# A change to a kernel

A Trainium2 kernel in raw Bass. Each change is traced through the code before it is run; then its result is given, and at the end why.

## The kernel

This version passes the check below. Parts that the changes do not touch are left out, as marked.

~~~python
import concourse.bass as bass
from concourse import mybir
from contextlib import ExitStack
FP32 = mybir.dt.float32
BF16 = mybir.dt.bfloat16
I32 = mybir.dt.int32
ALU = mybir.AluOpType
ACT = mybir.ActivationFunctionType
AXX = mybir.AxisListType.X
P = 128
D = 128
J = 8
CHUNK = P * J
W = J * D
HALF = W // 2
GROUP = 2 * P
HEADS = 4
HD = D // HEADS
HS = HD + 1
SUMS = HEADS * HS
# ... lines 21 to 26 stand in the diff
        return
    eng.wait_ge(sem, value)
class Chain:
    def __init__(self, eng, sem):
        self.eng, self.sem, self.base, self.k = eng, sem, 0, 0
# ... lines 32 to 35 left out
    def after(self, ticket):
        self.eng.wait_ge(self.sem, ticket)
    def sync(self):
        self.eng.wait_ge(self.sem, self.base + self.k)
    def enter(self, i, start, per):
        self.fixed = self.base + self.k
        self.base, self.k, self.start, self.per = i * per + (self.fixed - start * per), 0, start, per
    def leave(self, count):
        assert self.k == self.per, f"this loop's body marks {self.k}"
# ... lines 45 to 56 stand in the diff
    N = x.shape[0]
    E = src.shape[0]
    DE = edge_attr.shape[1]
    CHUNKS = -(-N // CHUNK)
    TAIL_P = (N - (CHUNKS - 1) * CHUNK) // J
    PAIRS = CHUNKS // 2
    NPAD = CHUNKS * CHUNK
    EDGE_COLS = -(-E // (4 * P)) * 4
    FULL_P = E // EDGE_COLS
    REM = E - FULL_P * EDGE_COLS
    GROUPS = EDGE_COLS // 2
# ... lines 68 to 74 stand in the diff
    def dram(name, cols):
        return nc.dram_tensor(name, (NPAD, cols), FP32, kind="Internal").ap()
    h_t, agg1, agg2 = dram("h", D), dram("agg1", D), dram("agg2", D)
    z2_t = nc.dram_tensor("z2_t", (CHUNKS, P, W), FP32, kind="Internal").ap()
    x1n_t, x2_t, x3_t = dram("x1n", D), dram("x2", D), dram("x3", D)
    state_t = dram("state", STATE)
    def chunked(table, rows=P):
        return table.rearrange("(m p j) f -> m p (j f)", p=P, j=J)
    def at(view, m, rows=P):
# ... lines 84 to 86 left out
    def node_rows(table, m, rows=P):
        if isinstance(m, int):
            v = table[m * CHUNK:m * CHUNK + rows * J, :]
            return v.rearrange("(p j) f -> p (j f)", j=J)
        body = table[0:(CHUNKS - 1) * CHUNK, :].rearrange("(m p j) f -> m p (j f)", p=P, j=J)
        return body[bass.ds(m, 1), :, :].rearrange("a p f -> (a p) f")
    def rows_of(m):
        return TAIL_P if isinstance(m, int) and m == CHUNKS - 1 else P
    with ctx:
# ... lines 96 to 102 left out
        WLT = [sb(f"WLT{n}", [P, D]) for n in range(3)]
# ... lines 104 to 106 left out
        keys = sb("keys", [P, 2 * EDGE_COLS])
        index = sb("index", [P, GROUPS, 4, 2], I32)
        lo_digit = sb("lo_digit", [P, EDGE_COLS])
        hi_digit = sb("hi_digit", [P, EDGE_COLS])
# ... lines 111 to 116 left out
        prepare(nc, locals())
        degrees_and_first_sum(nc, locals())
# ... lines 119 to 125 stand in the diff
        attention(nc, locals())
        last_layer_out(nc, locals())
class Turns:
    def __init__(self, eng, name):
        self.eng = eng
        self.count = eng.alloc_register(name)
        eng.reg_mov(self.count, 1)
    def wait(self, sem, t):
        self.eng.wait_ge(sem, t + 1 if isinstance(t, int) else self.count)
        self.eng.reg_add(self.count, self.count, 1)
# ... lines 136 to 145 left out
    def sb(self, name, shape, dt=FP32):
        return self.ctx.enter_context(self.nc.sbuf_tensor(f"{self.tag}_{name}", shape, dt))
    def ps(self, name, shape, dt=FP32):
        return self.ctx.enter_context(self.nc.psum_tensor(f"{self.tag}_{name}", shape, dt))
    def sem(self, name):
        self.sems.append(self.nc.alloc_semaphore(f"{self.tag}_{name}"))
        return self.sems[-1]
    def block(self):
        return self.ctx.enter_context(self.nc.Block())
def prepare(nc, g):
    N, E, DE = g["N"], g["E"], g["DE"]
    EC, GROUPS, FULL_P, REM, CHUNKS = g["EDGE_COLS"], g["GROUPS"], g["FULL_P"], g["REM"], g["CHUNKS"]
    keys, index, ident = g["keys"], g["index"], g["ident"]
    with Scope(nc, "prep") as sc:
# ... lines 160 to 163 left out
        xb = [sc.sb(f"xb{s}", [P, W]) for s in range(2)]
        hb = [sc.sb(f"hb{s}", [P, W]) for s in range(2)]
# ... lines 166 to 168 left out
        spare = sc.sb("spare", [P, 2 * GROUPS, 2])
# ... lines 170 to 182 left out
        raw_ready, consts_ready, pool_step = (sc.sem(n) for n in ("raw_ready", "consts_ready", "pool_step"))
        dve_step, wt_ready, keyb_ready, rows_ready, marked = (
            sc.sem(n) for n in ("dve_step", "wt_ready", "keyb_ready", "rows_ready", "marked"))
        block = sc.block()
        NPARAM = 16
        @block.sync
        def _(sp):
# ... lines 190 to 209 left out
            def load(i):
                for s in range(2):
# ... lines 212 to 214 left out
                    sp.dma_start(xb[s][0:r, :], g["node_rows"](g["x"], m, r)).then_inc(x_in[s], 16)
            loop_pairs(sp, g["PAIRS"], load)
        @block.scalar
        def _(act):
            h_v = g["chunked"](g["h_t"])
            act.wait_ge(scale_ready, 1)
            def scale(i):
                for s in range(2):
                    m = 2 * i + s
                    act.wait_ge(x_in[s], 16 * (i + 1))
                    wait(act, stored[s], 16 * i)
                    nc.scalar.mul(hb[s][:, :], xb[s][:, :], g["gin_scale"][:, 0:1]).then_inc(h_ready, 1)
                    act.wait_ge(h_ready, m + 1)
                    act.dma_start(g["at"](h_v, m), hb[s][:, :]).then_inc(stored[s], 16)
            loop_pairs(act, g["PAIRS"], scale)
            for s in range(2):
                act.wait_ge(stored[s], 16 * g["PAIRS"])
        @block.gpsimd
        def _(pool):
            nc.gpsimd.memset(raw[:, :, :], 0).then_inc(raw_ready, 1)
            nc.gpsimd.memset(g["ones_col"][:, :], 1.0)
            nc.gpsimd.memset(g["eps_col"][:, :], EPS)
            nc.gpsimd.memset(ident[:, :], 1.0)
            nc.gpsimd.memset(later_mask[:, :, :], 1.0)
            nc.gpsimd.memset(no_edge[:, :], float(N)).then_inc(pool_step, 1)
            pool.wait_ge(pool_step, 1)
            nc.gpsimd.affine_select(out=ident[:, :], in_=ident[:, :], compare_op=ALU.is_equal, fill=0.0,
                                    base=0, pattern=[[-1, P]], channel_multiplier=1)
            nc.gpsimd.affine_select(out=later_mask[:, :, :], in_=later_mask[:, :, :], compare_op=ALU.is_gt,
                                    fill=0.0, base=0, pattern=[[-P, 2], [1, GROUP]], channel_multiplier=-1)
            nc.gpsimd.affine_select(out=no_edge[:, :], in_=no_edge[:, :], compare_op=ALU.is_ge, fill=0.0,
                                    base=-E, pattern=[[1, EC]], channel_multiplier=EC)
            nc.gpsimd.iota(spare[:, :, :], pattern=[[0, 2 * GROUPS], [P, 2]], base=N + 1, channel_multiplier=1,
                           allow_small_or_imprecise_dtypes=True).then_inc(consts_ready, 1)
        @block.tensor
        def _(pe):
            pe.wait_ge(consts_ready, 1)
            pe.wait_ge(params_in, 16 * (NPARAM - 1))
            wide = [w1[:, 0, :], w1[:, 1, :], w2[:, 0, :], w2[:, 1, :]]
            for b, w in enumerate(wide):
                last = nc.tensor.transpose(pwt[b], w, ident[:, :])
            for n in range(2):
                last = nc.tensor.transpose(pwt[4 + n], wl[n][:, :], ident[:, :])
            last = nc.tensor.transpose(wps[:, 4, P:2 * P], wl[2][:, :], ident[:, :])
            last = nc.tensor.transpose(wps[0:DE, 5, P:2 * P], we[:, :], ident[:, :])
            last.then_inc(wt_ready, 1)
            def rows(i):
                for s in range(2):
                    q = 2 * i + s
                    pe.wait_ge(keyb_ready, q + 1)
                    wait(pe, marked, q - 1)
                    for c in range(2):
                        last = nc.tensor.matmul(key_rows[s][:, c * P:(c + 1) * P], keyb[s][:, c, :],
                                                ident[:, :], start=True, stop=True)
                    last.then_inc(rows_ready, 1)
            loop_pairs(pe, GROUPS, rows)
        @block.vector
        def _(dve):
            ch = Chain(dve, dve_step)
            dve.wait_ge(params_in, 16 * (NPARAM - 1))
            nc.vector.tensor_scalar(g["gin_scale"][:, :], g["gin_scale"][:, :], 1.0, None, ALU.add).then_inc(scale_ready, 1)
# ... lines 276 to 289 left out
            for n in range(2):
                ch.mark(nc.vector.tensor_tensor(keys[:, n * EC:(n + 1) * EC], keys[:, n * EC:(n + 1) * EC],
                                                no_edge[:, :], ALU.add))
# ... lines 293 to 303 left out
            ch.mark(nc.vector.tensor_tensor(g["hi_digit"][:, :], digit[:, 1, :], digit[:, 2, :], ALU.add))
# ... lines 305 to 309 left out
            def count(i):
                for s in range(2):
                    q = 2 * i + s
                    if s == 0 or not (isinstance(i, int) and i == GROUPS - 1):
# ... lines 314 to 322 left out
            loop_pairs(dve, GROUPS, count)
            dve.wait_ge(marked, 2 * GROUPS)
# ... lines 325 to 330 left out
            ch.mark(nc.vector.tensor_tensor(own[:, :], own[:, :], keys[:, :], ALU.add))
# ... lines 332 to 335 left out
            nc.vector.tensor_copy(index[:, :, 1, :], raw_v[:, 0, :, :])
            nc.vector.tensor_copy(index[:, :, 2, :], raw_v[:, 1, :, :])
# ... lines 338 to 343 stand in the diff
    DE, EC, GROUPS, EPAIRS = g["DE"], g["EDGE_COLS"], g["GROUPS"], g["EPAIRS"]
    FULL_P, REM, E, NCOLS = g["FULL_P"], g["REM"], g["E"], g["NCOLS"]
# ... lines 346 to 351 stand in the diff
        oi = [sc.sb(f"oi{s}", [P, 2], I32) for s in two]
        keyb = [sc.sb(f"keyb{s}", [P, 2, P]) for s in two]
# ... lines 354 to 362 left out
        p_attr = sc.ps("p_attr", [P, 512])
        p_sums = [sc.ps(f"p_sums{s}", [P, 512]) for s in two]
# ... lines 365 to 371 stand in the diff
            sc.sem(n) for n in ("attr_now_ready", "attrT_psum", "attrT_ready", "msg_psum", "attrT_used", "msg_ready"))
        summed, sums_ready, hot_ready, hot_used, ones_ready, deg_ready, sq_ready = (
            sc.sem(n) for n in ("summed", "sums_ready", "hot_ready", "hot_used", "ones_ready", "deg_ready", "sq_ready"))
        block = sc.block()
        HI2 = NCOLS - 512 if NCOLS > 512 else 0
        def last_pair(i):
            return isinstance(i, int) and i == EPAIRS - 1
        @block.sync
        def _(sp):
            sp.wait_ge(attr_zero, 1)
            ea = g["edge_attr"]
# ... lines 383 to 390 stand in the diff
                           allow_small_or_imprecise_dtypes=True).then_inc(cols_ready, 1)
            gathers, scatters = Turns(pool, sc.tag + "_gathers"), Turns(pool, sc.tag + "_scatters")
# ... lines 393 to 400 left out
            def step(i):
                for s in two:
# ... lines 403 to 406 left out
                    wait(pool, added, 32 * t)
                    scatters.wait(sums_ready, t)
                    for c in two:
                        pool.indirect_dma_start(h_t, bass.IndirectOffsetOnAxis(ap=oi[s][:, c:c + 1], axis=0),
                                                sums[s][:, c, :], None, compute_op=ALU.add).then_inc(added, 16)
            gather(0, 0)
            loop_pairs(pool, EPAIRS, step)
            pool.wait_ge(added, 32 * GROUPS)
        @block.tensor
        def _(pe):
# ... lines 417 to 436 left out
            def step(i):
                for s in two:
# ... lines 439 to 461 left out
                    last.then_inc(summed, 1)
# ... lines 463 to 466 left out
        def _(act):
# ... lines 468 to 475 left out
            def step(i):
                for s in two:
# ... lines 478 to 481 left out
                    wait(act, summed, t - 1)
                    nc.scalar.activation(flat(msg[s]), p_msg[s][:, 0:2 * D], ACT.Relu).then_inc(msg_ready, 1)
                    act.wait_ge(summed, t + 1)
                    wait(act, added, 32 * (t - 1))
                    nc.scalar.copy(sums[s][:, :, :].rearrange("p c f -> p (c f)"), p_sums[s][:, 0:2 * D]
                                   ).then_inc(sums_ready, 1)
            act.wait_ge(attr_in, 32)
# ... lines 489 to 493 left out
        def _(dve):
# ... lines 495 to 498 left out
            dve.wait_ge(cols_ready, 1)
# ... lines 500 to 508 left out
            def step(i):
                for s in two:
# ... lines 511 to 521 left out
                    wait(dve, summed, t - 1)
# ... lines 523 to 526 left out
                    wait(dve, added, 32 * (t - 1))
# ... lines 528 to 530 left out
            loop_pairs(dve, EPAIRS, step)
            dve.wait_ge(hot_used, GROUPS)
            last = nc.vector.tensor_scalar(g["deg1"][:, 0:min(NCOLS, 512)], p_deg[:, 0, 0:min(NCOLS, 512)], 1.0, None,
                                           ALU.add)
            if HI2:
                last = nc.vector.tensor_scalar(g["deg1"][:, 512:NCOLS], p_deg[:, 1, 0:HI2], 1.0, None, ALU.add)
# ... lines 537 to 539 left out
            nc.vector.reciprocal(g["norm2"][:, :], g["deg1"][:, :])
def first_norm(nc, g):
# ... lines 542 to 550 stand in the diff
        mean_z, var_z, std_z = (sc.sb(n, [P, 2]) for n in ("mean_z", "var_z", "std_z"))
        p_mom = sc.ps("p_mom", [P, 512])
        p_mean = sc.ps("p_mean", [P, 512])
        p_small = sc.ps("p_small", [P, 512])
        p_prod = sc.ps("p_prod", [P, 512])
# ... lines 556 to 562 stand in the diff
        aggv = g["chunked"](g["h_t"])
# ... lines 564 to 585 stand in the diff
            ch.mark(nc.vector.tensor_scalar(moments[:, D:D + 1], p_mean[:, 0:1], 1.0 / N, None, ALU.mult))
            dve.wait_ge(pe_step, 1)
# ... lines 588 to 593 left out
            ch.mark(nc.vector.tensor_tensor(mean_z[:, :], p_small[:, 0:2], g["b1c"][:, :], ALU.add))
# ... lines 595 to 603 left out
            ch.sync()
            ch.mark(nc.vector.tensor_tensor(g["t1"][:, :], mean_z[:, :], g["beta1c"][:, :], ALU.add))
# ... lines 606 to 613 stand in the diff
                    for j in range(J):
                        nc.tensor.matmul(p_mom[:, 0:D], hb[s][0:r, j, :], hb[s][0:r, j, :],
                                         start=first and j == 0, stop=final and j == J - 1)
# ... lines 617 to 623 stand in the diff
            nc.tensor.matmul(p_out[:, 0:D], mrow[:, :], mrow[:, :], start=True, stop=True).then_inc(pe_step, 1)
            for b in two:
# ... lines 626 to 635 left out
        def _(act):
            act.wait_ge(dve_step, 6)
            nc.scalar.activation(std_z[:, :], var_z[:, :], ACT.Sqrt, bias=g["eps_col"][:, 0:1]).then_inc(std_ready, 1)
def mlp(nc, g):
    CHUNKS, PAIRS, NPAD = g["CHUNKS"], g["PAIRS"], g["NPAD"]
    W1T, W2T, ident = g["W1T"], g["W2T"], g["ident"]
    with Scope(nc, "mlp") as sc:
        two = range(2)
        hb = [sc.sb(f"hb{s}", [P, W]) for s in two]
        hT = [sc.sb(f"hT{q}", [P, HALF]) for q in two]
        act1 = [sc.sb(f"act1{q}", [P, 2, HALF]) for q in two]
        z2 = [sc.sb(f"z2{s}", [P, W]) for s in two]
# ... lines 648 to 686 stand in the diff
                    pool.wait_ge(z2_ready, 2 * (m + 1))
                    pool.dma_start(g["at"](g["z2_t"], m), z2[s][:, :]).then_inc(stored[s], 16)
            loop_pairs(pool, PAIRS, store)
            for s in two:
                pool.wait_ge(stored[s], 16 * PAIRS)
        @block.vector
        def _(dve):
            def evacuate(i, s, q):
                u = 4 * i + 2 * s + q
                dve.wait_ge(h_used, u + 1)
# ... lines 697 to 727 left out
            loop_pairs(dve, PAIRS, step)
            count(PAIRS - 1, 1, 1)
            dve.wait_ge(z2_counted, 2 * CHUNKS)
# ... lines 731 to 735 left out
            ch.mark(nc.vector.tensor_tensor(mv[:, 0:1], mv[:, 0:1], g["b2c"][:, :], ALU.add))
# ... lines 737 to 775 left out
        def _(pe):
            def turn(i, s, q):
                u = 4 * i + 2 * s + q
                pe.wait_ge(h_in[s], 16 * (i + 1))
# ... lines 780 to 783 left out
                last.then_inc(h_used, 1)
# ... lines 785 to 818 left out
class NodeNorm:
# ... lines 820 to 834 left out
    def round(self, dve, ch, cur, prev, add_u=None, scale2=None, scale=None):
# ... lines 836 to 871 left out
        if cur:
            ch.after(counted)
            wait(dve, self.y_ready, m - 1)
            ch.mark(nc.vector.tensor_tensor(tot, st[:, :, 1], st[:, :, 4], ALU.add))
            ch.mark(nc.vector.tensor_tensor(dif, st[:, :, 1], st[:, :, 4], ALU.subtract))
            parts = ch.mark(nc.vector.tensor_tensor(m2, st[:, :, 2], st[:, :, 5], ALU.add))
# ... lines 878 to 884 left out
        if cur:
            ch.after(square)
            wait(dve, self.std_ready, m - 1)
            var = nc.vector.scalar_tensor_tensor(out=self.var[s][:, :], in0=m2, scalar=1.0 / D, in1=dif,
                                                 op0=ALU.mult, op1=ALU.add)
# ... lines 890 to 907 left out
    def apply_act(self, act, i, s):
        m = 2 * i + s
        act.wait_ge(self.scale_ready, m + 1)
        wait(act, self.stored[s], 16 * i)
        for j in range(J - ACT_ROWS, J):
            last = self.nc.scalar.activation(self.y[s][:, j, :], self.u[s][:, j, :], ACT.Identity,
                                             bias=self.shift[s][:, j:j + 1], scale=self.rstd[s][:, j:j + 1])
        last.then_inc(self.y_ready_act, 1)
    def store(self, act, i, s, where):
        m = 2 * i + s
        act.wait_ge(self.y_ready, m + 1)
# ... lines 919 to 927 stand in the diff
def flat(b):
    return b[:, :, :].rearrange("p j f -> p (j f)")
def ahead(pairs, i, s):
    return None if isinstance(i, int) and i == pairs - 1 and s == 1 else slot_step(i, s, 1)
def behind(i, s):
    if s == 1:
        return i, 0
    return None if isinstance(i, int) and i == 0 else (i - 1, 1)
def per_node(table, i, s):
    return table[:, bass.ds((2 * i + s) * J, J)]
def first_layer_out(nc, g):
    PAIRS = g["PAIRS"]
    with Scope(nc, "out1") as sc:
        two = range(2)
        xb = [sc.sb(f"xb{s}", [P, W]) for s in two]
        zb = [sc.sb(f"zb{s}", [P, W]) for s in two]
        rb = [sc.sb(f"rb{s}", [P, W]) for s in two]
        p_r = [sc.ps(f"p_r{s}", [P, W]) for s in two]
        nn = NodeNorm(nc, sc, g)
# ... lines 947 to 949 left out
        block = sc.block()
        outv = g["chunked"](g["x1n_t"])
        @block.sync
        def _(sp):
            def load(i, s):
                m = 2 * i + s
                r = g["rows_of"](m)
                wait(sp, r_ready, m - 1)
                sp.dma_start(zb[s][:, :], g["at"](g["z2_t"], m)).then_inc(z_in[s], 16)
                wait(sp, nn.u_ready, m - 1)
                sp.dma_start(xb[s][0:r, :], g["node_rows"](g["x"], m, r)).then_inc(x_in[s], 16)
            def step(i):
                for s in two:
                    if ahead(PAIRS, i, s):
                        load(*ahead(PAIRS, i, s))
            load(0, 0)
            loop_pairs(sp, PAIRS, step)
        @block.scalar
        def _(act):
            def relu(i, s):
                m = 2 * i + s
                act.wait_ge(z_in[s], 16 * (i + 1))
                wait(act, turned, m - 1)
                nc.scalar.activation(rb[s][:, :], zb[s][:, :], ACT.Relu, bias=g["t2"][:, 0:1],
# ... lines 974 to 988 stand in the diff
            def step(i):
                for s in two:
                    m = 2 * i + s
                    pe.wait_ge(r_ready, m + 1)
                    wait(pe, nn.u_ready, m - 1)
                    for j in range(J):
                        last = nc.tensor.transpose(p_r[s][:, j * D:(j + 1) * D], rb[s][:, j * P:(j + 1) * P],
                                                   g["ident"][:, :])
                    last.then_inc(turned, 1)
            loop_pairs(pe, PAIRS, step)
        @block.vector
        def _(dve):
            ch = Chain(dve, nn.step)
            def add(i, s):
                m = 2 * i + s
                dve.wait_ge(x_in[s], 16 * (i + 1))
                dve.wait_ge(turned, m + 1)
                nn.free_u(dve, m)
                nc.vector.tensor_tensor(flat(nn.u[s]), p_r[s][:, :], xb[s][:, :], ALU.add).then_inc(nn.u_ready, 1)
            def step(i):
                for s in two:
                    prev = behind(i, s)
                    nn.round(dve, ch, (i, s), prev, add_u=lambda: add(i, s),
# ... lines 1012 to 1018 stand in the diff
        two = range(2)
        gi = [sc.sb(f"gi{s}", [P, 2], I32) for s in two]
# ... lines 1021 to 1025 left out
        p_keys = [sc.ps(f"p_keys{s}", [P, 512]) for s in two]
        p_sums = [sc.ps(f"p_sums{s}", [P, 512]) for s in two]
        arrived = [sc.sem(f"arrived{s}") for s in two]
# ... lines 1029 to 1037 stand in the diff
                wait(pool, summed, t - 1)
                gathers.wait(gi_ready, t)
                for c in two:
                    pool.indirect_dma_start(rows[s][:, c, :], None, table,
                                            bass.IndirectOffsetOnAxis(ap=gi[s][:, c:c + 1], axis=0)
                                            ).then_inc(arrived[s], 16)
            def step(i):
                for s in two:
                    t = 2 * i + s
                    if ahead(EPAIRS, i, s):
                        gather(*ahead(EPAIRS, i, s))
                    pool.wait_ge(oi_ready, t + 1)
                    wait(pool, added, 32 * t)
                    scatters.wait(sums_ready, t)
                    for c in two:
                        pool.indirect_dma_start(acc, bass.IndirectOffsetOnAxis(ap=oi[s][:, c:c + 1], axis=0),
                                                sums[s][:, c, :], None, compute_op=ALU.add).then_inc(added, 16)
            gather(0, 0)
            loop_pairs(pool, EPAIRS, step)
            pool.wait_ge(added, 32 * GROUPS)
        @block.tensor
        def _(pe):
# ... lines 1060 to 1067 left out
            def step(i):
                for s in two:
                    t = 2 * i + s
                    if ahead(EPAIRS, i, s):
                        spread(*ahead(EPAIRS, i, s))
# ... lines 1073 to 1079 left out
                    last.then_inc(summed, 1)
            spread(0, 0)
            loop_pairs(pe, EPAIRS, step)
        @block.scalar
        def _(act):
            def step(i):
                for s in two:
                    t = 2 * i + s
                    act.wait_ge(summed, t + 1)
                    wait(act, added, 32 * (t - 1))
                    nc.scalar.copy(sums[s][:, :, :].rearrange("p c f -> p (c f)"), p_sums[s][:, 0:2 * D]
                                   ).then_inc(sums_ready, 1)
            loop_pairs(act, EPAIRS, step)
        @block.vector
        def _(dve):
# ... lines 1095 to 1104 left out
            def step(i):
                for s in two:
# ... lines 1107 to 1110 left out
                    wait(dve, summed, t - 1)
# ... lines 1112 to 1115 left out
                    wait(dve, added, 32 * (t - 1))
# ... lines 1117 to 1121 left out
def convolve(nc, g, tag, table, acc, result, WT):
    PAIRS = g["PAIRS"]
    first = tag == "l1"
    with Scope(nc, "conv_" + tag) as sc:
        two = range(2)
# ... lines 1127 to 1133 left out
        nn = NodeNorm(nc, sc, g)
# ... lines 1135 to 1138 left out
        block = sc.block()
        xv, av, outv = (g["chunked"](t) for t in (table, acc, result))
        @block.sync
        def _(sp):
            def load(i, s):
                m = 2 * i + s
                wait(sp, v_ready, m - 1)
                sp.dma_start(flat(xb[s]), g["at"](xv, m)).then_inc(x_in[s], 16)
                if not first:
                    wait(sp, turned, m - 1)
                sp.dma_start(flat(ab[s]), g["at"](av, m)).then_inc(a_in[s], 16)
            def step(i):
                for s in two:
                    if ahead(PAIRS, i, s):
                        load(*ahead(PAIRS, i, s))
            load(0, 0)
            loop_pairs(sp, PAIRS, step)
        @block.gpsimd
        def _(pool):
            def step(i):
                for s in two:
                    m = 2 * i + s
                    pool.wait_ge(x_in[s], 16 * (i + 1))
                    if first:
                        pool.wait_ge(a_in[s], 16 * (i + 1))
                        wait(pool, turned, m - 1)
                        nc.gpsimd.tensor_tensor(flat(gb[s]), flat(xb[s]), flat(ab[s]), ALU.add
                                                ).then_inc(g_ready, 1)
                        wait(pool, nn.u_ready, m - 1)
# ... lines 1168 to 1171 left out
                    else:
                        wait(pool, nn.u_ready, m - 1)
                        nc.gpsimd.tensor_tensor(vb[s][:, :, :], xb[s][:, :, :],
                                                g["bL2_all"][:, :].unsqueeze(1).to_broadcast([P, J, D]), ALU.add
                                                ).then_inc(v_ready, 1)
            loop_pairs(pool, PAIRS, step)
        @block.tensor
        def _(pe):
# ... lines 1180 to 1189 left out
            def step(i):
                for s in two:
                    m = 2 * i + s
                    if ahead(PAIRS, i, s):
                        turn(*ahead(PAIRS, i, s))
                    pe.wait_ge(gT_ready, m + 1)
                    wait(pe, nn.u_ready, m - 1)
# ... lines 1197 to 1201 left out
            loop_pairs(pe, PAIRS, step)
        @block.scalar
        def _(act):
            def evacuate(i, s):
                m = 2 * i + s
                act.wait_ge(turned, m + 1)
                wait(act, o_ready, m - 1)
# ... lines 1209 to 1223 stand in the diff
            ch = Chain(dve, nn.step)
            def add(i, s):
                m = 2 * i + s
                dve.wait_ge(v_ready, m + 1)
                dve.wait_ge(o_ready, m + 1)
                nn.free_u(dve, m)
                nc.vector.tensor_tensor(flat(nn.u[s]), p_o[s][:, :], flat(vb[s]), ALU.add).then_inc(nn.u_ready, 1)
            def step(i):
                for s in two:
                    prev = behind(i, s)
                    nn.round(dve, ch, (i, s), prev, add_u=lambda: add(i, s),
                             scale2=per_node(g["norm2"], i, s) if first else None,
                             scale=per_node(g["norm"], *prev) if first and prev else None)
            loop_pairs(dve, PAIRS, step, ch, 18 if first else 14)
            nn.round(dve, ch, None, (PAIRS - 1, 1), scale=per_node(g["norm"], PAIRS - 1, 1) if first else None)
def attention(nc, g):
    GROUPS, EPAIRS = g["GROUPS"], g["EPAIRS"]
    keys, index, ident, x3_t, state_t, WT = (g[n] for n in ("keys", "index", "ident", "x3_t", "state_t", "WLT"))
    WT = WT[2]
    SCALE = HD ** -0.5
    with Scope(nc, "attn") as sc:
        two = range(2)
# ... lines 1246 to 1259 left out
        old = [sc.sb(f"old{s}", [P, 2, STATE]) for s in two]
        new = [sc.sb(f"new{s}", [P, 2, STATE]) for s in two]
        drop = [sc.sb(f"drop{s}", [P, 2, 2, HEADS]) for s in two]
        keep = [sc.sb(f"keep{s}", [P, 2, 2, HEADS]) for s in two]
        part = sc.sb("part", [P, 2, SUMS])
# ... lines 1265 to 1272 left out
        names = ("gi_ready", "oi_ready", "keyb_ready", "rows_ready", "eq_ready", "turned", "endsT_ready", "ft_psum",
                 "ft_ready", "logit_ready", "logit_rows", "peak_ready", "weight_ready", "terms_ready", "summed",
                 "drop_ready", "keep_ready", "new_ready", "shift_used", "dve_step", "gap_ready")
        S = {n: sc.sem(n) for n in names}
        block = sc.block()
# ... lines 1278 to 1282 left out
        def _(pool):
# ... lines 1284 to 1312 left out
            pool.wait_ge(state_out, 32 * GROUPS)
        @block.tensor
        def _(pe):
# ... lines 1316 to 1344 left out
            def back(i, s):
# ... lines 1346 to 1354 left out
                last.then_inc(S["summed"], 1)
# ... lines 1356 to 1368 left out
        def _(act):
            def front(i, s):
# ... lines 1371 to 1376 left out
                nc.scalar.copy(flat(ft[s]), p_ft[:, :]).then_inc(S["ft_ready"], 1)
            def weigh(i, s):
                t = 2 * i + s
                act.wait_ge(S["gap_ready"], t + 1)
                wait(act, S["summed"], t - 1)
# ... lines 1382 to 1398 left out
        def _(dve):
# ... lines 1400 to 1417 left out
            def front(i, s):
                t = 2 * i + s
                dve.wait_ge(S["rows_ready"], t + 1)
                wait(dve, S["summed"], t - 1)
# ... lines 1422 to 1429 left out
                ch.mark(nc.vector.tensor_reduce(logit[s][:, :, :], heads(prod[:, :, :]), AXX, ALU.add))
                ch.mark(nc.vector.tensor_scalar(below[:, :, :], eq[s][:, :, :], 1.0, -LOWEST, ALU.subtract, ALU.mult))
# ... lines 1432 to 1436 left out
                for c in two:
                    for h in range(HEADS):
                        last = nc.vector.tensor_tensor_reduce(
                            out=shifted[:, c, h, :], in0=p_logit[:, h, :], in1=below[:, c, :], scale=1.0,
                            scalar=LOWEST, op0=ALU.add, op1=ALU.max, accum_out=peak[s][:, c, h:h + 1])
# ... lines 1442 to 1450 left out
            def join(i, s):
                t = 2 * i + s
                dve.wait_ge(state_in[s], 32 * (i + 1))
                new_max = new[s][:, :, SUMS:STATE]
                ch.mark(nc.vector.tensor_tensor(new_max, old[s][:, :, SUMS:STATE], peak[s][:, :, :], ALU.max))
                ch.sync()
                ch.mark(nc.vector.tensor_tensor(drop[s][:, 0, :, :], old[s][:, :, SUMS:STATE], new_max, ALU.subtract))
# ... lines 1458 to 1460 left out
                dve.wait_ge(S["summed"], t + 1)
                p_s = p_sums[s][:, 0:2 * SUMS].rearrange("p (c f) -> p c f", c=2)
                def kept(k):
                    return keep[s][:, k, :, :]
                ch.mark(nc.vector.tensor_tensor(heads(new[s][:, :, 0:SUMS]), heads(old[s][:, :, 0:SUMS]),
# ... lines 1466 to 1469 left out
                nc.vector.tensor_tensor(new[s][:, :, 0:SUMS], new[s][:, :, 0:SUMS], part[:, :, :], ALU.add
                                        ).then_inc(S["new_ready"], 1)
# ... lines 1472 to 1482 stand in the diff
            state_indices(0, 0)
            front(0, 0)
            loop_pairs(dve, EPAIRS, step, ch, 14)
def last_layer_out(nc, g):
    PAIRS = g["PAIRS"]
    with Scope(nc, "out4") as sc:
        two = range(2)
        xb = [sc.sb(f"xb{s}", [P, J, D]) for s in two]
        sb_ = [sc.sb(f"state{s}", [P, J, STATE]) for s in two]
# ... lines 1492 to 1494 left out
        nn = NodeNorm(nc, sc, g)
# ... lines 1496 to 1498 left out
        block = sc.block()
        xv, sv = g["chunked"](g["x3_t"]), g["chunked"](g["state_t"])
        @block.sync
        def _(sp):
            def load(i, s):
                m = 2 * i + s
                wait(sp, mean_ready, m - 1)
                sp.dma_start(flat(sb_[s]), g["at"](sv, m)).then_inc(s_in[s], 16)
                wait(sp, nn.u_ready, m - 1)
                sp.dma_start(flat(xb[s]), g["at"](xv, m)).then_inc(x_in[s], 16)
            def step(i):
                for s in two:
                    if ahead(PAIRS, i, s):
                        load(*ahead(PAIRS, i, s))
            load(0, 0)
            loop_pairs(sp, PAIRS, step)
        @block.gpsimd
        def _(pool):
            def step(i):
                for s in two:
                    m = 2 * i + s
                    pool.wait_ge(inv_ready, m + 1)
                    wait(pool, nn.u_ready, m - 1)
                    nc.gpsimd.tensor_tensor(
                        mean_ft[s][:, :, :].rearrange("p j (h f) -> p j h f", h=HEADS),
                        sb_[s][:, :, 0:SUMS].rearrange("p j (h f) -> p j h f", h=HEADS)[:, :, :, 0:HD],
                        inv[s][:, :, :].unsqueeze(3).to_broadcast([P, J, HEADS, HD]), ALU.mult
                        ).then_inc(mean_ready, 1)
            loop_pairs(pool, PAIRS, step)
        @block.scalar
# ... lines 1529 to 1540 stand in the diff
            ch = Chain(dve, nn.step)
            def invert(i, s):
                m = 2 * i + s
                dve.wait_ge(s_in[s], 16 * (i + 1))
                d = sb_[s][:, :, 0:SUMS].rearrange("p j (h f) -> p j h f", h=HEADS)[:, :, :, HD]
                ch.mark(nc.vector.scalar_tensor_tensor(out=den[:, :, :], in0=d, scalar=0.0, in1=d,
                                                       op0=ALU.is_equal, op1=ALU.add))
# ... lines 1548 to 1551 left out
            def add(i, s):
# ... lines 1553 to 1555 left out
                nn.free_u(dve, m)
                nc.vector.scalar_tensor_tensor(out=flat(nn.u[s]), in0=flat(xb[s]), scalar=2.0, in1=flat(mean_ft[s]),
                                               op0=ALU.mult, op1=ALU.add).then_inc(nn.u_ready, 1)
            def step(i):
                for s in two:
                    if ahead(PAIRS, i, s):
                        invert(*ahead(PAIRS, i, s))
                    nn.round(dve, ch, (i, s), behind(i, s), add_u=lambda: add(i, s))
            invert(0, 0)
            loop_pairs(dve, PAIRS, step, ch, 16)
            nn.round(dve, ch, None, (PAIRS - 1, 1))
# ... lines 1567 to 1586 left out
~~~

## The check

Each version is built for the chip and then run in the instruction-level simulator with its race detector on. The run must end, and the outputs must be finite and agree with the reference within bounds. A version can fail by a data race, a semaphore race, a deadlock, NaN or inf, wrong values, a read of memory that it has not written, or a refusal by the build. The simulator fills memory that was never written with NaN and refuses most reads of bytes that still belong to an earlier tile.

## Change 1, to the kernel above

~~~diff
--- before.py
+++ after.py
@@ -21,6 +21,7 @@
 STATE = SUMS + HEADS
 EPS = 1e-5
 LOWEST = -3.0e38
+UNROLL = 7
 ACT_ROWS = 4
 def wait(eng, sem, value):
     if isinstance(value, int) and value <= 0:
@@ -45,12 +46,13 @@
         self.base, self.k = self.fixed + count * self.per, 0
 def loop_pairs(eng, pairs, body, chain=None, per=0):
     body(0)
-    with eng.Fori(1, pairs - 1) as i:
+    if pairs > 2:
+        with eng.Fori(1, pairs - 1) as i:
+            if chain:
+                chain.enter(i, 1, per)
+            body(i)
         if chain:
-            chain.enter(i, 1, per)
-        body(i)
-    if chain:
-        chain.leave(pairs - 2)
+            chain.leave(pairs - 2)
     body(pairs - 1)
 def gnn_kernel(nc, x, src, dst, edge_attr, We, be, W1, b1, g1, beta1, W2, b2, g2, beta2, eps,
                WL1, WL2, bL2, WL3, out):
@@ -68,7 +70,7 @@
     EPAIRS = GROUPS // 2
     NCOLS = CHUNKS * J
     assert CHUNKS % 2 == 0 and (N - (CHUNKS - 1) * CHUNK) % J == 0 and N + GROUP < NPAD
-    assert PAIRS > 2 and EPAIRS > 2
+    assert CHUNKS % UNROLL == 0 and PAIRS > 2 and EPAIRS > 2 and GROUPS >= CHUNKS
     ctx = ExitStack()
     def sb(name, shape, dt=FP32):
         return ctx.enter_context(nc.sbuf_tensor(name, shape, dt))
@@ -119,7 +121,7 @@
         first_norm(nc, locals())
         mlp(nc, locals())
         first_layer_out(nc, locals())
-        aggregate(nc, locals(), "l1", x1n_t, agg1, EDGE_COLS, 1, 0)
+        aggregate(nc, locals(), "l1", x1n_t, agg1, EDGE_COLS, 1, 0, clear_state=True)
         convolve(nc, locals(), "l1", x1n_t, agg1, x2_t, WLT[0])
         aggregate(nc, locals(), "l2", x2_t, agg2, 0, 2, 3)
         convolve(nc, locals(), "l2", x2_t, agg2, x3_t, WLT[1])
@@ -338,6 +340,15 @@
             nc.vector.tensor_copy(index[:, :, 3, :], own_v[:, 0, :, :])
 def gathered(i, s, lag=0):
     return 32 * (i + 1 - lag)
+def clear_tables(sp, g, tables, cleared, pace, pairs):
+    def clear(i):
+        for s in range(2):
+            m = 2 * i + s
+            wait(sp, pace, m - 1)
+            for table, value in tables:
+                sp.dma_start(g["at"](g["chunked"](table), m), value).then_inc(cleared, 16)
+    loop_pairs(sp, pairs, clear)
+    sp.wait_ge(cleared, 16 * len(tables) * 2 * pairs)
 def slot_step(i, s, ahead):
     return i + (s + ahead) // 2, (s + ahead) % 2
 def degrees_and_first_sum(nc, g):
@@ -346,6 +357,7 @@
     keys, index, ident, x, h_t = g["keys"], g["index"], g["ident"], g["x"], g["h_t"]
     with Scope(nc, "l0") as sc:
         two = range(2)
+        zero = sc.sb("zero", [P, W])
         attr = sc.sb("attr", [P, EC, DE])
         columns = sc.sb("columns", [P, max(NCOLS, P)])
         gi = [sc.sb(f"gi{s}", [P, 2], I32) for s in two]
@@ -365,7 +377,8 @@
         p_msg = [sc.ps(f"p_msg{s}", [P, 512]) for s in two]
         p_deg = sc.ps("p_deg", [P, 2, 512])
         arrived = [sc.sem(f"arrived{s}") for s in two]
-        attr_in, cols_ready, attr_zero, added = (sc.sem(n) for n in ("attr_in", "cols_ready", "attr_zero", "added"))
+        attr_in, cols_ready, attr_zero, zero_ready, added, cleared = (
+            sc.sem(n) for n in ("attr_in", "cols_ready", "attr_zero", "zero_ready", "added", "cleared"))
         gi_ready, oi_ready, keyb_ready, rows_ready, eq_ready = (
             sc.sem(n) for n in ("gi_ready", "oi_ready", "keyb_ready", "rows_ready", "eq_ready"))
         attr_now_ready, attrT_psum, attrT_ready, msg_psum, attrT_used, msg_ready = (
@@ -383,8 +396,11 @@
             sp.dma_start(attr[0:FULL_P, :, :],
                          ea[0:FULL_P * EC, :].rearrange("(p k) f -> p k f", k=EC)).then_inc(attr_in, 16)
             sp.dma_start(attr[FULL_P:FULL_P + 1, 0:REM, :], ea[FULL_P * EC:E, :][None, :, :]).then_inc(attr_in, 16)
+            clear_tables(sp, g, [(g["agg1"], zero[:, :]), (g["agg2"], zero[:, :])], cleared, summed, g["PAIRS"])
         @block.gpsimd
         def _(pool):
+            nc.gpsimd.memset(zero[:, :], 0.0).then_inc(zero_ready, 1)
+            pool.wait_ge(zero_ready, 1)
             nc.gpsimd.memset(attr[96:P, :, :], 0.0).then_inc(attr_zero, 1)
             pool.wait_ge(attr_zero, 1)
             nc.gpsimd.iota(columns[:, :], pattern=[[1, max(NCOLS, P)]], base=0, channel_multiplier=0,
@@ -542,9 +558,9 @@
     N, CHUNKS, PAIRS = g["N"], g["CHUNKS"], g["PAIRS"]
     moments, W1T = g["moments"], g["W1T"]
     with Scope(nc, "bn1") as sc:
-        two = range(2)
-        hb = [sc.sb(f"hb{s}", [P, J, D]) for s in two]
-        hsum = [sc.sb(f"hsum{s}", [P, D]) for s in two]
+        two, slots = range(2), range(UNROLL)
+        hb = [sc.sb(f"hb{s}", [P, J, D]) for s in slots]
+        hsum = [sc.sb(f"hsum{s}", [P, D]) for s in slots]
         mrow = sc.sb("mrow", [1, D])
         cov = sc.sb("cov", [P, D])
         prod = sc.sb("prod", [P, 2 * D])
@@ -556,7 +572,7 @@
         p_row = sc.ps("p_row", [1, 512])
         p_out = sc.ps("p_out", [P, 512])
         p_var = sc.ps("p_var", [P, 512])
-        h_in = [sc.sem(f"h_in{s}") for s in two]
+        h_in = [sc.sem(f"h_in{s}") for s in slots]
         hsum_ready, h_used, dve_step, pe_step, std_ready = (
             sc.sem(n) for n in ("hsum_ready", "h_used", "dve_step", "pe_step", "std_ready"))
         block = sc.block()
@@ -564,22 +580,22 @@
         @block.sync
         def _(sp):
             def load(i):
-                for s in two:
-                    m = 2 * i + s
-                    wait(sp, hsum_ready, m - 1)
-                    wait(sp, h_used, m - 1)
+                for s in slots:
+                    m = UNROLL * i + s
+                    wait(sp, hsum_ready, m - UNROLL + 1)
+                    wait(sp, h_used, m - UNROLL + 1)
                     sp.dma_start(flat(hb[s]), g["at"](aggv, m)).then_inc(h_in[s], 16)
-            loop_pairs(sp, PAIRS, load)
+            loop_pairs(sp, CHUNKS // UNROLL, load)
         @block.vector
         def _(dve):
             def add(i):
-                for s in two:
-                    m = 2 * i + s
+                for s in slots:
+                    m = UNROLL * i + s
                     dve.wait_ge(h_in[s], 16 * (i + 1))
-                    wait(dve, h_used, m - 1)
+                    wait(dve, h_used, m - UNROLL + 1)
                     nc.vector.tensor_reduce(hsum[s][:, :], hb[s][:, :, :].rearrange("p j f -> p f j"), AXX, ALU.add
                                             ).then_inc(hsum_ready, 1)
-            loop_pairs(dve, PAIRS, add)
+            loop_pairs(dve, CHUNKS // UNROLL, add)
             ch = Chain(dve, dve_step)
             dve.wait_ge(h_used, CHUNKS)
             nc.vector.tensor_scalar(moments[:, 0:D], p_mom[:, 0:D], 1.0 / N, None, ALU.mult)
@@ -606,8 +622,8 @@
         @block.tensor
         def _(pe):
             def products(i):
-                for s in two:
-                    m = 2 * i + s
+                for s in slots:
+                    m = UNROLL * i + s
                     r = g["rows_of"](m)
                     pe.wait_ge(h_in[s], 16 * (i + 1))
                     first, final = isinstance(i, int) and m == 0, isinstance(i, int) and m == CHUNKS - 1
@@ -617,7 +633,7 @@
                     pe.wait_ge(hsum_ready, m + 1)
                     nc.tensor.matmul(p_mean[:, 0:1], hsum[s][0:r, :], g["ones_col"][0:r, :], start=first, stop=final
                                      ).then_inc(h_used, 1)
-            loop_pairs(pe, PAIRS, products)
+            loop_pairs(pe, CHUNKS // UNROLL, products)
             pe.wait_ge(dve_step, 1)
             nc.tensor.transpose(p_row[0:1, 0:P], moments[:, D:D + 1], g["ident"][:, :]).then_inc(pe_step, 1)
             pe.wait_ge(dve_step, 2)
@@ -648,39 +664,27 @@
         stats = sc.sb("stats", [P, 2 * CHUNKS, 6])
         mv = sc.sb("mv", [P, 2])
         std = sc.sb("std", [P, 1])
-        zero = sc.sb("zero", [P, W])
-        fresh = sc.sb("fresh", [P, J, STATE])
         p_hT = [sc.ps(f"p_hT{q}", [P, HALF]) for q in two]
         p_z1 = [sc.ps(f"p_z1{q}", [P, 2, HALF]) for q in two]
         p_z2 = [sc.ps(f"p_z2{q}", [P, HALF]) for q in two]
         h_in = [sc.sem(f"h_in{s}") for s in two]
         stored = [sc.sem(f"stored{s}") for s in two]
-        cleared, zero_ready, pool_step = (sc.sem(n) for n in ("cleared", "zero_ready", "pool_step"))
         h_used, hT_ready, z1_ready, act1_ready, z2_psum, z2_ready, z2_counted = (
             sc.sem(n) for n in ("h_used", "hT_ready", "z1_ready", "act1_ready", "z2_psum", "z2_ready",
                                 "z2_counted"))
         dve_step, std_ready = sc.sem("dve_step"), sc.sem("std_ready")
         block = sc.block()
         aggv = g["chunked"](g["h_t"])
-        cleared_tables = [(g["chunked"](g["agg1"]), zero[:, :]), (g["chunked"](g["agg2"]), zero[:, :]),
-                          (g["chunked"](g["state_t"]), fresh[:, :, :].rearrange("p j f -> p (j f)"))]
         @block.sync
         def _(sp):
-            sp.wait_ge(zero_ready, 1)
             def load(i):
                 for s in two:
                     m = 2 * i + s
                     wait(sp, h_used, 2 * (m - 1))
                     sp.dma_start(hb[s][:, :], g["at"](aggv, m)).then_inc(h_in[s], 16)
-                    for table, value in cleared_tables:
-                        sp.dma_start(g["at"](table, m), value).then_inc(cleared, 16)
             loop_pairs(sp, PAIRS, load)
-            sp.wait_ge(cleared, 16 * 3 * CHUNKS)
         @block.gpsimd
         def _(pool):
-            nc.gpsimd.memset(zero[:, :], 0.0)
-            nc.gpsimd.memset(fresh[:, :, 0:SUMS], 0.0)
-            nc.gpsimd.memset(fresh[:, :, SUMS:STATE], LOWEST).then_inc(zero_ready, 1)
             def store(i):
                 for s in two:
                     m = 2 * i + s
@@ -919,9 +923,6 @@
         act.wait_ge(self.y_ready_act, m + 1)
         rows = where.shape[0]
         act.dma_start(where, self.y[s][0:rows, :, :].rearrange("p j f -> p (j f)")).then_inc(self.stored[s], 16)
-    def out(self, act, i, s, where):
-        self.apply_act(act, i, s)
-        self.store(act, i, s, where)
     def finish(self, sp, pairs):
         for s in range(2):
             sp.wait_ge(self.stored[s], 16 * pairs)
@@ -974,15 +975,18 @@
                                      scale=g["a2"][:, 0:1]).then_inc(r_ready, 1)
             def step(i):
                 for s in two:
+                    b = behind(i, s)
+                    if b:
+                        nn.apply_act(act, *b)
                     if ahead(PAIRS, i, s):
                         relu(*ahead(PAIRS, i, s))
                     nn.root(act, i, s)
-                    if behind(i, s):
-                        b = behind(i, s)
-                        nn.out(act, *b, g["at"](outv, 2 * b[0] + b[1]))
+                    if b:
+                        nn.store(act, *b, g["at"](outv, 2 * b[0] + b[1]))
             relu(0, 0)
             loop_pairs(act, PAIRS, step)
-            nn.out(act, PAIRS - 1, 1, g["at"](outv, 2 * PAIRS - 1))
+            nn.apply_act(act, PAIRS - 1, 1)
+            nn.store(act, PAIRS - 1, 1, g["at"](outv, 2 * PAIRS - 1))
             nn.finish(act, PAIRS)
         @block.tensor
         def _(pe):
@@ -1012,7 +1016,7 @@
                              scale=per_node(g["norm"], *prev) if prev else None)
             loop_pairs(dve, PAIRS, step, ch, 16)
             nn.round(dve, ch, None, (PAIRS - 1, 1), scale=per_node(g["norm"], PAIRS - 1, 1))
-def aggregate(nc, g, tag, table, acc, key_at, gather_kind, owner_kind):
+def aggregate(nc, g, tag, table, acc, key_at, gather_kind, owner_kind, clear_state=False):
     EC, GROUPS, EPAIRS = g["EDGE_COLS"], g["GROUPS"], g["EPAIRS"]
     keys, index, ident = g["keys"], g["index"], g["ident"]
     with Scope(nc, "sum_" + tag) as sc:
@@ -1029,9 +1033,20 @@
         added, gi_ready, oi_ready, keyb_ready, rows_ready, eq_ready, summed, sums_ready = (
             sc.sem(n) for n in ("added", "gi_ready", "oi_ready", "keyb_ready", "rows_ready", "eq_ready", "summed",
                                 "sums_ready"))
+        if clear_state:
+            fresh = sc.sb("fresh", [P, J, STATE])
+            fresh_ready, cleared = sc.sem("fresh_ready"), sc.sem("cleared")
         block = sc.block()
+        if clear_state:
+            @block.sync
+            def _(sp):
+                sp.wait_ge(fresh_ready, 1)
+                clear_tables(sp, g, [(g["state_t"], flat(fresh))], cleared, summed, g["PAIRS"])
         @block.gpsimd
         def _(pool):
+            if clear_state:
+                nc.gpsimd.memset(fresh[:, :, 0:SUMS], 0.0)
+                nc.gpsimd.memset(fresh[:, :, SUMS:STATE], LOWEST).then_inc(fresh_ready, 1)
             gathers, scatters = Turns(pool, sc.tag + "_gathers"), Turns(pool, sc.tag + "_scatters")
             def gather(i, s):
                 t = 2 * i + s
@@ -1209,15 +1224,18 @@
                 nc.scalar.copy(gT[s][:, :], p_g[s][:, :]).then_inc(gT_ready, 1)
             def step(i):
                 for s in two:
+                    b = behind(i, s)
+                    if b:
+                        nn.apply_act(act, *b)
                     if ahead(PAIRS, i, s):
                         evacuate(*ahead(PAIRS, i, s))
                     nn.root(act, i, s)
-                    if behind(i, s):
-                        b = behind(i, s)
-                        nn.out(act, *b, g["at"](outv, 2 * b[0] + b[1]))
+                    if b:
+                        nn.store(act, *b, g["at"](outv, 2 * b[0] + b[1]))
             evacuate(0, 0)
             loop_pairs(act, PAIRS, step)
-            nn.out(act, PAIRS - 1, 1, g["at"](outv, 2 * PAIRS - 1))
+            nn.apply_act(act, PAIRS - 1, 1)
+            nn.store(act, PAIRS - 1, 1, g["at"](outv, 2 * PAIRS - 1))
             nn.finish(act, PAIRS)
         @block.vector
         def _(dve):
@@ -1472,11 +1490,12 @@
                 dve.wait_ge(S["new_ready"], t + 1)
             def step(i):
                 for s in two:
-                    join(i, s)
                     if second_next(i, s):
                         indices(*second_next(i, s))
                     if ahead(EPAIRS, i, s):
                         state_indices(*ahead(EPAIRS, i, s))
+                    join(i, s)
+                    if ahead(EPAIRS, i, s):
                         front(*ahead(EPAIRS, i, s))
             indices(0, 0)
             indices(0, 1)
@@ -1529,12 +1548,15 @@
         def _(act):
             def step(i):
                 for s in two:
+                    b = behind(i, s)
+                    if b:
+                        nn.apply_act(act, *b)
                     nn.root(act, i, s)
-                    if behind(i, s):
-                        b = behind(i, s)
-                        nn.out(act, *b, g["node_rows"](g["out"], 2 * b[0] + b[1], P))
+                    if b:
+                        nn.store(act, *b, g["node_rows"](g["out"], 2 * b[0] + b[1], P))
             loop_pairs(act, PAIRS, step)
-            nn.out(act, PAIRS - 1, 1, g["node_rows"](g["out"], 2 * PAIRS - 1, g["TAIL_P"]))
+            nn.apply_act(act, PAIRS - 1, 1)
+            nn.store(act, PAIRS - 1, 1, g["node_rows"](g["out"], 2 * PAIRS - 1, g["TAIL_P"]))
             nn.finish(act, PAIRS)
         @block.vector
         def _(dve):
~~~

### Trace

1. The hunks, in order.
- `UNROLL = 7`: a new constant.
- `loop_pairs`: `Fori` and `chain.leave` now run only if `pairs > 2`.
- Asserts: `CHUNKS % UNROLL == 0` and `GROUPS >= CHUNKS` are added.
- The l1 `aggregate` call gets `clear_state=True`.
- New helper `clear_tables`: SP DMAs on `cleared`, paced by `summed`.
- l0: new `zero` [P, W], `zero_ready`, `cleared`; agg1 and agg2 are cleared here.
- bn1: `hb`, `hsum` and `h_in` go from 2 to 7 slots, with new wait values on SP, DVE and PE.
- mlp: `zero`, `fresh`, `zero_ready`, `cleared` and the clearing DMAs are removed.
- NodeNorm: `out` is removed; out1, conv and out4 call `apply_act` at the head of the step and `store` at its end.
- `aggregate`: optional `fresh` [P, J, STATE], `fresh_ready`, `cleared` and an SP program.
- attention DVE `step`: `indices` and `state_indices` move before `join`; `front` stays after it.

2. `loop_pairs` with `pairs` = 2: body(0), then body(1). With 3: body(0), one `Fori` trip at i=1, body(2). Chained calls use PAIRS or EPAIRS, both asserted above 2, so `enter` and `leave` still pair. CHUNKS must be a multiple of 14. At 14, bn1 gets `CHUNKS // UNROLL` = 2, exactly the case the new `if` admits. The input sizes are not printed; a size that breaks an assert would be refused, and nothing printed shows one.

3. bn1 SP. m = 7i+s, and the waits are `hsum_ready` and `h_used` ≥ m-6. For i=0 the values run from -6 to 0, and `wait` skips them all. At m=7 (slot 0) both must reach 1: chunk 0 is reduced and its mean matmul complete. At m=13 both must be 7, meaning chunk 6 is done. `h_used` is incremented by the p_mean matmul, issued after the eight p_mom matmuls. The Trainium skill's TensorE page states that MATMULs complete in program order, so 1 covers the reads of hb[0] too. No off-by-one.

4. bn1 DVE. hsum[s] for m is rewritten after `h_used` ≥ m-6, so the matmul reading chunk m-7's sum is complete. `h_in[s]` ≥ 16(i+1): can a later load meet that wait? Slot s's next load is issued only after both consumers finish the old chunk, so one DMA is in flight per semaphore. `h_used` ends at CHUNKS, which `dve.wait_ge(h_used, CHUNKS)` expects.

5. bn1 PE. `first` holds only for i=0, s=0. `final` and the TAIL_P rows need an int m = CHUNKS-1; the last body has i = CHUNKS/7-1, s=6, m = CHUNKS-1. Every chunk is visited once, and start is set once in each of p_mom and p_mean, which are separate tensors. hb takes 7·4096 = 28672 B and hsum 3584 B, a growth of 23040 B in a scope with few other printed buffers. The persistent total depends on EDGE_COLS and cannot be formed.

6. l0 clearing: is `zero` written before SP reads it? Pool does `memset(zero).then_inc(zero_ready, 1)`, waits for it, and only then issues the attr memset that raises `attr_zero`. SP opens with `sp.wait_ge(attr_zero, 1)`, so the ordering holds transitively, and all [P, W] bytes are written.

7. Pace in l0. The largest `summed` wait is (CHUNKS-1)-1 = CHUNKS-2. PE adds one per group, GROUPS in total, and GROUPS ≥ CHUNKS is asserted. The attr DMAs that ACT waits for are issued before clearing starts, so PE progress does not need SP again. Two DMAs per chunk give 16·2·2·PAIRS, exactly the final wait. Intermediate values of the shared `cleared` are never waited for.

8. Are the tables clear before use? agg1 and agg2 are cleared in l0, while l0 scatters into `h_t`. agg1 is first accumulated in sum_l1, agg2 in sum_l2, both after the full `cleared` wait and later blocks. state_t is cleared in sum_l1 and used first in attention. mlp loses only the wait for its removed buffers; its `h_in` and `h_used` handshake remains.

9. `fresh` in sum_l1: 8·136·4 = 4352 B per partition. Two Pool memsets cover 0:132 and 132:136, and only the second increments. Does that cover the first? Each Q7 core takes its own partitions of successive instructions in order, and completion means data landed on all eight; the second completing therefore means each core had finished the first. SP waits for `fresh_ready`. `flat(fresh)` is [P, 1088], matching `chunked(state_t)` with 136 columns. The clearing count is 16·1·2·PAIRS.

10. The ACT reorder: can `apply_act(m-1)` at the head of step m stall for ever? It needs scale_ready(m-1), from DVE round m with `prev` = m-1. In out1 that round needs turned(m), hence r_ready(m), and `relu(m)` ran in ACT step m-1. root(m-1) also ran in step m-1. In conv, `add(m)` needs o_ready(m), hence gT_ready(m), and `evacuate(m)` ran in step m-1. In out4 the mean comes from Pool and the inverse from DVE, neither behind ACT. So round m's printed inputs need nothing from ACT step m. Lines 836 to 871, 878 to 884 and 890 to 907, which hold the rest of `round`, are left out.

11. Buffers under that reorder. y[s] is guarded in `apply_act` by `stored[s]` ≥ 16·i; the store of m-3 is issued in step m-2, before the apply of m-1 in step m. `store` still waits for y_ready and y_ready_act. The last chunk gets apply and store after the loop. No caller of `out` remains in the printed lines. rstd and shift rest on `scale_ready`, whose increment is unseen.

12. Attention. New order at t: indices(t+2), state_indices(t+1), join(t), front(t+1). Which cover did join(t) give? Its waits on state_in(t) and summed(t) implied that gather t had read gi and that earlier scatters were done. The index routines now need their own waits, and those must not depend on join(t). Their bodies, lines 1400 to 1417, are left out. The natural conditions are gather t complete and scatter t-1 complete: gather t was enabled by indices(t), and scatter t-1 by join(t-1), so neither would form a cycle. A wait for summed(t) would be dangerous if gap_ready comes from join, but no printed line shows one.

13. DVE neighbours there. peak(t) from front(t) is now followed by index work before join(t), so the old adjacency is loosened. join still ends with `dve.wait_ge(S["new_ready"], t + 1)` before front(t+1), so its writes are finished. The routines are the same and are called equally often in a full trip, so the chain's 14 marks stand.

14. Weighing. Every printed count closes. The riskiest newly placed write is indices(t+2) into gi before join(t), whose guard is unseen. The riskiest printed access is SP reading `zero`, closed by `sp.wait_ge(attr_zero, 1)` behind `pool.wait_ge(zero_ready, 1)`. A pass is expected; the remaining risk is a race or a deadlock in the attention reorder.

Verdict before the run: it passes the check (chance of passing: 82 in 100).

### Result

The version passed the check.

## Why change 1 passed

A near version failed with a data race:

~~~text
RaceCondition: Serialization hazard (Pool instruction with Q7 core 6 writing SBUF partitions 96-111 then Pool instruction with Q7 core 0 writing SBUF partitions 96-111): the earlier instruction is Pool instruction #16 and engine Pool is only synchronized with Pool instructions through #15 when the current instruction issues; two Q7 cores both reading, or both writing, the same 16 SBUF partitions at the same time can corrupt data and hang the Pool engine (seen on trn2 hardware). Make the Pool engine wait for the earlier instruction's completion before it issues the current one.
Earlier instruction:
[cut]
~~~

From that version to this one:

~~~diff
--- before.py
+++ after.py
@@ -378,6 +378,6 @@
         p_deg = sc.ps("p_deg", [P, 2, 512])
         arrived = [sc.sem(f"arrived{s}") for s in two]
-        attr_in, cols_ready, attr_zero, added, cleared = (
-            sc.sem(n) for n in ("attr_in", "cols_ready", "attr_zero", "added", "cleared"))
+        attr_in, cols_ready, attr_zero, zero_ready, added, cleared = (
+            sc.sem(n) for n in ("attr_in", "cols_ready", "attr_zero", "zero_ready", "added", "cleared"))
         gi_ready, oi_ready, keyb_ready, rows_ready, eq_ready = (
             sc.sem(n) for n in ("gi_ready", "oi_ready", "keyb_ready", "rows_ready", "eq_ready"))
@@ -400,5 +400,6 @@
         @block.gpsimd
         def _(pool):
-            nc.gpsimd.memset(zero[:, :], 0.0)
+            nc.gpsimd.memset(zero[:, :], 0.0).then_inc(zero_ready, 1)
+            pool.wait_ge(zero_ready, 1)
             nc.gpsimd.memset(attr[96:P, :, :], 0.0).then_inc(attr_zero, 1)
             pool.wait_ge(attr_zero, 1)
~~~

The easiest place to break was Pool's start in `degrees_and_first_sum`. The new `memset(zero[:, :], 0.0)` covers all 128 partitions, and the next Pool instruction is `memset(attr[96:P, :, :], 0.0)`. In a Pool compute instruction the Q7 cores are counted from the operand's start partition. Core 6 therefore writes partitions 96-111 of `zero`, and core 0 writes partitions 96-111 of `attr`. The buffers differ, but the partitions are the same. The skill's GPSIMD page adds that consecutive Pool instructions are no barrier between cores.

The near version had the two memsets back to back, and the message names core 6 then core 0 on partitions 96-111, which matches this pair. The passing version differs only in `.then_inc(zero_ready, 1)`, `pool.wait_ge(zero_ready, 1)` and the semaphore they use. The deciding rule comes from the message: two Q7 cores must not both write the same 16 partitions at once, and Pool must wait for the earlier instruction's completion.

Before the change, the `attr` memset was the first Pool instruction printed in that block, with no `zero` memset in front of it. The two `fresh` memsets in `aggregate` both start at partition 0, so each core keeps its own partitions, and they write disjoint columns, so no wait is needed between them.

On a chip. No chip run of this version is shown, and a pass in the simulator leaves that open.

The trace in hindsight. The forecast was right. Step 6 quoted the deciding wait, but as the order that lets SP read `zero`. It did not ask why Pool itself must wait before a memset of another buffer that starts at partition 96. In step 9 both `fresh` operands start at partition 0, so each core keeps its own partitions; the trace did not compare the starts of `zero` and `attr` in this way. Steps 10 and 11 rest partly on left-out lines of `round`. Steps 12 and 13 rest on left-out index routines in `attention`, including the guess at their natural conditions. The pass settles, for the simulator, the doubts about a race or deadlock there, about space and about the new asserts.

To carry over. When a Pool compute instruction is added beside one whose operand starts at another partition, map the Q7 cores from each start. If different cores write the same 16 partitions, look for a Pool wait on the earlier completion, even where the buffers differ.
